# Attention key steps: new repeat cycle for which steps use the single-product ("whole") path and which use the hi/lo ("split") path

A Trainium2 kernel in raw Bass, reviewed for correctness before it was run.

## The reference

~~~python
import numpy as np
import jax
import jax.numpy as jnp
def _softmax(x, axis=-1):
    return jax.nn.softmax(x, axis=axis)
def _gelu(x):
    return jax.nn.gelu(x, approximate=True)
def _silu(x):
    return jax.nn.silu(x)
def _sigmoid(x):
    return jax.nn.sigmoid(x)
def _layernorm(x, axis=-1, eps=1e-05):
    m = jnp.mean(x, axis=axis, keepdims=True)
    v = jnp.var(x, axis=axis, keepdims=True)
    return (x - m) / jnp.sqrt(v + eps)
def _scatter_add(tgt, idx, src, axis=0):
    return tgt.at[idx].add(src)
def _segment_sum(src, seg, n):
    return jax.ops.segment_sum(src, seg, n)
kernel_name = 'mk_macaron_d1_jaxref_r8_023bc1'
def setup_inputs(seed: int=0):
    np.random.seed(seed)
    _w = jnp.asarray
    def _L0_attn_setup():
        import jax, jax.numpy as jnp
        import numpy as np
        KEY_DIM = 16
        key = jax.random.key(seed)
        k1, k2, k3, k4, k5 = jax.random.split(key, 5)
        B, N, D, H, KD, VD = (2, 256, 128, 16, 16, 64)
        return {'x': jax.random.normal(k1, (B, N, D), dtype=jnp.float32), 'query_proj': jax.random.normal(k2, (H, KD, D), dtype=jnp.float32) * 0.02, 'key_proj': jax.random.normal(k3, (H, KD, D), dtype=jnp.float32) * 0.02, 'value_proj': jax.random.normal(k4, (H, VD, D), dtype=jnp.float32) * 0.02, 'output_proj': jax.random.normal(k5, (D, H, VD), dtype=jnp.float32) * 0.02}
    _L0_attn_in = _L0_attn_setup()
    def _L0_ffn_setup():
        import jax, jax.numpy as jnp
        import numpy as np
        NS, L, H = (8, 256, 128)
        M, E, K = (512, 8, 2)
        EPS = 1e-09
        key = jax.random.key(seed)
        ks = jax.random.split(key, 5)
        s = 0.02
        return {'x': jax.random.normal(ks[0], (NS, L, H), jnp.float32), 'Wr': jax.random.normal(ks[1], (H, E), jnp.float32) * s, 'br': jnp.zeros((E,), jnp.float32), 'W1': jax.random.normal(ks[2], (E, H, M), jnp.float32) * s, 'b1': jnp.zeros((E, M), jnp.float32), 'W2': jax.random.normal(ks[3], (E, M, H), jnp.float32) * s, 'b2': jnp.zeros((E, H), jnp.float32)}
    _L0_ffn_in = _L0_ffn_setup()
    _d = {'L0_attn_x': _L0_attn_in['x'], 'L0_attn_query_proj': _L0_attn_in['query_proj'], 'L0_attn_key_proj': _L0_attn_in['key_proj'], 'L0_attn_value_proj': _L0_attn_in['value_proj'], 'L0_attn_output_proj': _L0_attn_in['output_proj'], 'L0_ffn_Wr': _L0_ffn_in['Wr'], 'L0_ffn_br': _L0_ffn_in['br'], 'L0_ffn_W1': _L0_ffn_in['W1'], 'L0_ffn_b1': _L0_ffn_in['b1'], 'L0_ffn_W2': _L0_ffn_in['W2'], 'L0_ffn_b2': _L0_ffn_in['b2']}
    _x0 = _d['L0_attn_x']
    _d['L0_attn_x'] = jax.random.normal(jax.random.fold_in(jax.random.key(seed), 1), (2, 1024, 128), dtype=_x0.dtype)
    del _x0
    return _d
def reference(L0_attn_x, L0_attn_query_proj, L0_attn_key_proj, L0_attn_value_proj, L0_attn_output_proj, L0_ffn_Wr, L0_ffn_br, L0_ffn_W1, L0_ffn_b1, L0_ffn_W2, L0_ffn_b2):
    def _L0_attn_ref(x, query_proj, key_proj, value_proj, output_proj):
        import jax, jax.numpy as jnp
        import numpy as np
        KEY_DIM = 16
        q = jnp.einsum('bnd,hkd->bnhk', x, query_proj)
        k = jnp.einsum('bnd,hkd->bnhk', x, key_proj)
        v = jnp.einsum('bnd,hvd->bnhv', x, value_proj)
        sim = jnp.einsum('bnkh,bmhk->bnhm', q, k)
        scale = jnp.asarray(1.0 / np.sqrt(KEY_DIM), dtype=sim.dtype)
        attn = jax.nn.softmax(sim * scale, axis=1)
        o = jnp.einsum('bnhm,bmhv->bnhv', attn, v)
        return jnp.einsum('bnhv,dhv->bnd', o, output_proj)
    def _L0_ffn_ref(x, Wr, br, W1, b1, W2, b2):
        import jax, jax.numpy as jnp
        import numpy as np
        NS, L, H = (8, 256, 128)
        M, E, K = (512, 8, 2)
        EPS = 1e-09
        ns, seq, h = x.shape
        flat = x.reshape(-1, h)
        logits = flat @ Wr + br
        probs = jax.nn.softmax(logits, axis=-1)
        vals, idx = jax.lax.top_k(probs, K)
        w = vals / (jnp.sum(vals, axis=-1, keepdims=True) + EPS)
        out_acc = jnp.zeros_like(flat)
        weight_acc = jnp.zeros((flat.shape[0],), flat.dtype)
        for e in range(E):
            we = jnp.sum(w * (idx == e), axis=-1)
            hmid = jax.nn.gelu(flat @ W1[e] + b1[e], approximate=False)
            y = hmid @ W2[e] + b2[e]
            out_acc = out_acc + we[:, None] * y
            weight_acc = weight_acc + we
        out = out_acc / (weight_acc[:, None] + EPS)
        return out.reshape(ns, seq, h)
    x = L0_attn_x
    x = x + 0.5 * _L0_ffn_ref(_layernorm(x, axis=-1), L0_ffn_Wr, L0_ffn_br, L0_ffn_W1, L0_ffn_b1, L0_ffn_W2, L0_ffn_b2)
    x = x + _L0_attn_ref(_layernorm(x, axis=-1), L0_attn_query_proj, L0_attn_key_proj, L0_attn_value_proj, L0_attn_output_proj)
    x = x + 0.5 * _L0_ffn_ref(_layernorm(x, axis=-1), L0_ffn_Wr, L0_ffn_br, L0_ffn_W1, L0_ffn_b1, L0_ffn_W2, L0_ffn_b2)
    return x
_drawn_inputs = setup_inputs
def setup_inputs(seed=0):
    import zlib
    import numpy as np
    out = dict(_drawn_inputs(seed))
    spreads = {'L0_ffn_br': (0.0, 0.1), 'L0_ffn_b1': (0.0, 0.469), 'L0_ffn_b2': (0.0, 0.1)}
    factors = {'L0_attn_query_proj': 8.0,
     'L0_attn_key_proj': 8.0,
     'L0_attn_value_proj': 8.0,
     'L0_attn_output_proj': 8.0}
    for name, (base, spread) in spreads.items():
        noise = np.random.default_rng([zlib.crc32(name.encode()), seed]).standard_normal(out[name].shape)
        drawn = base * np.exp(spread * noise) if base else spread * noise
        out[name] = jnp.asarray(drawn.astype(out[name].dtype))
    for name, factor in factors.items():
        out[name] = (out[name] * factor).astype(out[name].dtype)
    return out
~~~

## The kernel before

This version passed the check below.

Parts that the change does not touch are left out, as marked.

~~~python
import concourse.bass as bass
from concourse import mybir
from contextlib import ExitStack
F32 = mybir.dt.float32
F32R = mybir.dt.float32r
ALU = mybir.AluOpType
ACT = mybir.ActivationFunctionType
AX = mybir.AxisListType
P = 128
D = 128
B, N = 2, 1024
TOK = B * N
NT = TOK // P
GR = TOK // 512
TPG = NT // GR
E, M = 8, 512
MC = M // P
H, KD, VD = 16, 16, 64
QUAD = 4
QUADS = H // QUAD
MT = N // P
LN_EPS = 1e-5
EPS = 1e-9
SCALE = float(KD) ** -0.5
PARTS = 4
C_ID, C_PRI = 0, P
C_W = P + E
def macaron_kernel(nc, x, cst, wqk, wv, wo, wr, br, w1, b1, w2, b2, out):
    ctx = ExitStack()
    with ctx:
        def sem(name):
            return ctx.enter_context(nc.semaphore(name))
        def sb(name, shape, dt, stack=ctx):
            return stack.enter_context(nc.sbuf_tensor(name, shape, dt))
        ps = ctx.enter_context(nc.psum_tensor("ps", [P, 8 * 512], F32))
# ... lines 36 to 79 left out
        RING = 4
        att = ExitStack()
        V = sb("V", [P, NT, H * VD], F32, att)
# ... lines 83 to 107 left out
        qkd = nc.dram_tensor("qk_parts", [2, H, 2, KD, TOK], F32, kind="Internal").ap()
        gd = [nc.dram_tensor(f"gates{f}", [P, P], F32, kind="Internal").ap() for f in range(2)]
# ... lines 110 to 240 left out
        SKEW = 3
# ... lines 242 to 323 left out
                    if first and s == 2:
                        pe.wait_ge(F.g, 1)
                        nc.tensor.transpose(bank(7)[:, 0:P], gte[:, :, :].rearrange("p e t -> p (e t)"),
                                            ident).then_inc(F.gT, 1)
                    for mc in range(MC):
                        if not (last and s == 2 * GR - 1):
                            hidden(i, s + 1, mc)
                        if first and s == 3 and mc == 0:
                            pe.wait_ge(F.gTs, 1)
                        output(i, s, mc)
            ffn_units(pe, body)
            pe.wait_ge(F.gelu, GR * E * MC)
            for g in range(GR):
                pe.wait_ge(F.acc, A0 + GR * (E - 1) + g + 1)
                back_pe(pe, F.after, g)
        def ffn_act(act, F):
            act.wait_ge(F.sh, 1)
            nc.scalar.activation(pr[:, :, :], pr[:, :, :], ACT.Exp).then_inc(F.ex, 1)
            def front(i, s):
                u = s // GR % 2
                if s % GR == 0:
                    act.wait_ge(F.b1[u], i * 16 + (s // (2 * GR) + 1) * 16)
                for mc in range(MC):
                    act.wait_ge(F.h, i * 32 + (4 * s + mc + 1))
                    act.wait_ge(F.lo, i * 32 + (4 * s + mc + 1))
                    nc.scalar.activation(hf[:, mc, :], bank(mc), ACT.Gelu,
                                         bias=b1_sb[:, u, mc:mc + 1]).then_inc(F.gelu, 1)
            def back(i, s):
                if next_expert(i, s):
                    u = (s // GR + 1) % 2
                    e = i * 2 + s // GR
                    act.wait_ge(F.y, e * 4 + Y0)
                    act.wait_ge(F.w[u], (i + (s // GR + 1) // 2) * 32 + 32)
                    high_weights(F, u)
            def body(i, first, last):
                for s in range(2 * GR):
                    if not (last and s == 2 * GR - 1):
                        front(i, s + 1)
                    back(i, s)
            front(0, 0)
            ffn_units(act, body)
        def ffn_pool(pool, F):
            nc.gpsimd.memset(acc[:, :], 0.0).then_inc(F.acc0, 1)
            if F.f == 0:
                first_weights_pool(pool, F)
                att_weights_pool(pool)
            def body(i, first, last):
                for s in range(2 * GR):
                    tt = s % GR
                    pool.wait_ge(F.scaled, i * 8 + (s + 1 + S0))
                    a = acc[:, tt * 512:(tt + 1) * 512]
                    nc.gpsimd.tensor_tensor(a, a, ysc[:, s % 2, :], ALU.add).then_inc(F.acc, 1)
                    if tt == GR - 2 and not last:
                        pool.wait_ge(F.whi, i * 2 + (s // GR + 3))
                        low_weights(F, s // GR)
            pool.wait_ge(F.whi, 2)
            low_weights(F, 1)
            pool.wait_ge(F.acc0, 1)
            ffn_units(pool, body)
        def ffn_dve(dve, F):
            dve.wait_ge(F.logit, GR)
            nc.vector.tensor_tensor(pr[:, :, :], bank(5)[:, 0:NT * E].rearrange("p (t e) -> p t e", e=E),
                                    br_sb[:, :].unsqueeze(1).broadcast_to([P, NT, E]), ALU.add).then_inc(F.lg, 1)
            dve.wait_ge(F.lg, 1)
            nc.vector.tensor_reduce(col[:, :], pr[:, :, :], AX.X, ALU.max).then_inc(F.lg, 1)
            dve.wait_ge(F.lg, 2)
            nc.vector.tensor_tensor(pr[:, :, :], pr[:, :, :], col[:, :].unsqueeze(2).broadcast_to([P, NT, E]),
                                    ALU.subtract).then_inc(F.sh, 1)
            nc.vector.memset(mark[:, 0 + 4 * F.f:1 + 4 * F.f], 0.0).then_inc(F.scaled, S0)
            nc.vector.memset(mark[:, 1 + 4 * F.f:2 + 4 * F.f], 0.0).then_inc(F.acc, A0)
            nc.vector.memset(mark[:, 2 + 4 * F.f:3 + 4 * F.f], 0.0).then_inc(F.y, Y0)
            nc.vector.memset(mark[:, 3 + 4 * F.f:4 + 4 * F.f], 0.0).then_inc(F.lo, L0)
            def router():
                count = [0]
                def link(ins):
                    count[0] += 1
                    ins.then_inc(F.chain, 1)
                def linked():
                    dve.wait_ge(F.chain, count[0])
                def over(t):
                    return t.unsqueeze(2).broadcast_to([P, NT, E])
                dve.wait_ge(F.ex, 1)
                link(nc.vector.tensor_reduce(col[:, :], pr[:, :, :], AX.X, ALU.add))
                yield
                linked()
                link(nc.vector.reciprocal(rcol[:, :], col[:, :]))
                yield
                linked()
                link(nc.vector.tensor_tensor(pr[:, :, :], pr[:, :, :], over(rcol[:, :]), ALU.mult))
                for k in range(2):
                    src = (pr, rest)[k]
                    one = pick[:, k, :, :]
                    yield
                    linked()
                    link(nc.vector.tensor_reduce(col[:, :], src[:, :, :], AX.X, ALU.max))
                    yield
                    linked()
                    link(nc.vector.tensor_tensor(one, src[:, :, :], over(col[:, :]), ALU.is_equal))
                    yield
                    linked()
                    link(nc.vector.tensor_tensor(gw[:, :, :], one, priority.unsqueeze(1).broadcast_to([P, NT, E]),
                                                 ALU.mult))
                    yield
                    linked()
                    link(nc.vector.tensor_reduce(col[:, :], gw[:, :, :], AX.X, ALU.max))
                    yield
                    linked()
                    link(nc.vector.tensor_tensor(one, gw[:, :, :], over(col[:, :]), ALU.is_equal))
                    if k == 0:
                        yield
                        linked()
                        link(nc.vector.scalar_tensor_tensor(rest[:, :, :], one, -2.0, pr[:, :, :], ALU.mult, ALU.add))
                yield
                linked()
                link(nc.vector.tensor_tensor(gw[:, :, :], pick[:, 0, :, :], pick[:, 1, :, :], ALU.add))
                yield
                linked()
                link(nc.vector.tensor_tensor(gw[:, :, :], gw[:, :, :], pr[:, :, :], ALU.mult))
                for last in range(2):
                    yield
                    linked()
                    link(nc.vector.tensor_reduce(col[:, :], gw[:, :, :], AX.X, ALU.add))
                    yield
                    linked()
                    link(nc.vector.tensor_scalar(col[:, :], col[:, :], EPS, None, ALU.add))
                    yield
                    linked()
                    link(nc.vector.reciprocal(rcol[:, :], col[:, :]))
                    yield
                    linked()
                    if not last:
                        link(nc.vector.tensor_tensor(gw[:, :, :], gw[:, :, :], over(rcol[:, :]), ALU.mult))
                nc.vector.scalar_tensor_tensor(gte[:, :, :].rearrange("p e t -> p t e"), gw[:, :, :], 0.5,
                                               over(rcol[:, :]), ALU.mult, ALU.mult).then_inc(F.g, 1)
            def front(i, s, gates=iter(())):
                dve.wait_ge(F.y, i * 8 + (s + Y0 - 1))
                for mc in range(MC):
                    dve.wait_ge(F.gelu, i * 32 + (4 * s + mc + 1))
                    nc.vector.tensor_copy(hhi[:, s % 2, mc, :], hf[:, mc, :]).then_inc(F.hi, 1)
                    next(gates, None)
                    dve.wait_ge(F.hi, i * 32 + (4 * s + mc + 1))
                    nc.vector.tensor_tensor(hlo[:, s % 2, mc, :], hf[:, mc, :], hhi[:, s % 2, mc, :].bitcast(F32),
                                            ALU.subtract).then_inc(F.lo, 1)
                    next(gates, None)
            def back(i, s):
                u, tt = s // GR, s % GR
                if tt == 0:
                    dve.wait_ge(F.gb[u], i * 16 + 16)
                dve.wait_ge(F.y, i * 8 + (s + 1 + Y0))
                dve.wait_ge(F.acc, i * 8 + (s + A0 - 1))
                nc.vector.scalar_tensor_tensor(ysc[:, s % 2, :], bank(4 + s % 4), b2_sb[:, bass.ds(i * 2 + u, 1)],
                                               gb[:, u, tt * 512:(tt + 1) * 512], ALU.add,
                                               ALU.mult).then_inc(F.scaled, 1)
            def body(i, first, last):
                for s in range(2 * GR):
                    if not (last and s + SKEW >= 2 * GR):
                        front(i, s + SKEW)
                    back(i, s)
            gates = router()
            for _ in range(3):
                next(gates)
            for s in range(SKEW):
                front(0, s, gates)
            for _ in gates:
                pass
            dve.wait_ge(F.gT, 1)
            nc.vector.tensor_copy(gT[:, :], bank(7)[:, 0:P]).then_inc(F.gTs, 1)
            ffn_units(dve, body)
        s_wv = sem("s_wv")
        s_wqk = sem("s_wqk")
        s_whi = sem("s_whi")
        s_wlo = sem("s_wlo")
        s_qk = sem("s_qk")
        s_qkhi = sem("s_qkhi")
        s_qklo = sem("s_qklo")
        s_st = [sem(f"s_st{u}") for u in range(4)]
        s_v = sem("s_v")
        s_va = sem("s_va")
        s_vq = [sem(f"s_vq{u}") for u in range(2)]
        s_k0 = sem("s_k0")
        s_a0 = sem("s_a0")
        s_pair = [sem(f"s_pair{u}") for u in range(2)]
        s_wo = [sem(f"s_wo{u}") for u in range(2)]
        s_s = sem("s_s")
        s_max = sem("s_max")
        s_exp = sem("s_exp")
        s_hi = sem("s_hi")
        s_lo = sem("s_lo")
        s_rs = sem("s_rs")
        s_vsh = sem("s_vsh")
        s_vsl = sem("s_vsl")
        s_vsn = sem("s_vsn")
        s_av = sem("s_av")
        s_avh = sem("s_avh")
        s_o = sem("s_o")
        s_op = sem("s_op")
        s_sum = sem("s_sum")
        EXP0, LO0, AV0, O0, OP0, SUM0 = 3, RING, 8, 2, 4, 3
        STEPS = 4 * MT
        PST = 2 * MT
        CYCLE = 8
        WHOLE = [1, 4, 6]
        SPLIT = [r for r in range(CYCLE) if r not in WHOLE]
        def step(i, b, s):
            return i * STEPS + (b * QUADS * STEPS + s)
        def kind(s):
            return WHOLE if s % CYCLE in WHOLE else SPLIT
        def is_whole(s):
            return kind(s) is WHOLE
        def nth(i, b, s):
            n, per_quad = len(kind(s)), STEPS // CYCLE * len(kind(s))
            return i * per_quad + (b * QUADS * per_quad + s // CYCLE * n + kind(s).index(s % CYCLE))
        def slot_of(s):
            return nth(0, 0, s) % (2 if is_whole(s) else RING)
        def wait_slot(eng, i, b, s):
            used = s - 1
            while kind(used) is not kind(s) or slot_of(used) != slot_of(s):
                used -= 1
            eng.wait_ge(s_av, step(i, b, used + (AV0 + 1)))
        LEAD = 6
        OUTS = STEPS // MT
        def ring_slot(s):
            r = s % STEPS
            return (r + sum(x < r for x in range(LEAD % MT, STEPS, MT))) % 3
        OUT_SLOT = (LEAD % MT + 1) % 3
        def out_bank(i, b, s):
            very_last = isinstance(i, int) and b == B - 1 and s == STEPS + MT - 1
            return 2 * (ring_slot(STEPS - 1) if very_last else OUT_SLOT)
        def out_number(i, b, s):
            return i * OUTS + (b * QUADS * OUTS + (s + 1) // MT - 2)
        ROTATED = range(MT, STEPS + MT)
        def quads(eng, b, body):
            with eng.Fori(0, QUADS - 1) as i:
                body(i, b)
            body(QUADS - 1, b)
        def placed(i, b, s):
            if s >= STEPS and isinstance(i, int) and i == QUADS - 1:
                i, b, s = 0, b + 1, s - STEPS
            return (i, b, s) if b < B else None
        def head(i, b, h):
            return i * 4 + (b * H + h)
        UNITS = [(what, hg, g) for g in range(GR) for what in range(2) for hg in range(2)]
        def att_sync(sp):
            def load_pair(b, j, u):
                cols = slice(b * N, (b + 1) * N)
                for hh in range(2):
                    for part in range(2):
                        rows = slice(hh * 64 + 2 * part * KD, hh * 64 + 2 * (part + 1) * KD)
                        src = qkd[0, bass.ds(j * 2 + hh, 1), part, :, cols].broadcast_to([2, KD, N])
                        sp.dma_start(qs[rows, u, :].bitcast(F32), src).then_inc(s_pair[u], 16)
                    rows = slice(hh * 64, hh * 64 + PARTS * KD)
                    src = qkd[1, bass.ds(j * 2 + hh, 1), :, :, cols].rearrange("a c k n -> (a c k) n")
                    src = src.unsqueeze(0).broadcast_to([2, 2 * KD, N])
                    sp.dma_start(ks[rows, u, hh, :].bitcast(F32), src).then_inc(s_pair[u], 16)
            def load_wo(j, u):
                for part in range(2):
                    sp.dma_start(wo_sb[part * VD:(part + 1) * VD, 2 * u:2 * u + 2, :],
                                 wo[bass.ds(j * 2, 2), :, :].rearrange("a v d -> v a d")).then_inc(s_wo[u], 16)
            def load_values(b, j, u):
                src = V[:, b * MT:(b + 1) * MT, bass.ds(j * (2 * VD), 2 * VD)]
                sp.dma_start(vq[:, u, :, :], src).then_inc(s_vq[u], 16)
            def stage(n):
                what, hg, g = UNITS[n]
                sp.wait_ge(s_qklo, n + 1)
                rows = slice(hg * 8, hg * 8 + 8)
                for part, st in enumerate((sthi, stlo)):
                    dst = qkd[what, rows, part, :, g * 512:(g + 1) * 512]
                    sp.dma_start(dst, st[:, n % 4, :].bitcast(F32)).then_inc(s_st[n % 4], 16)
            early_units = len(UNITS) * 3 // 4
            for n in range(early_units):
                stage(n)
            for u in range(4):
                sp.wait_ge(s_st[u], 32 * len(UNITS) // B // 4)
            sp.wait_ge(s_k0, 1)
            load_pair(0, 0, 0)
            for n in range(early_units, len(UNITS)):
                stage(n)
            load_pair(0, 1, 1)
            sp.wait_ge(s_va, NT)
            for p in range(2):
                load_values(0, p, p)
            for p in range(2):
                load_wo(p, p)
            for u in range(4):
                sp.wait_ge(s_st[u], 32 * len(UNITS) // 4)
            def body(i, b):
                wrapped = isinstance(i, int)
                if wrapped and b == B - 1:
                    return
                for u in range(2):
                    sp.wait_ge(s_s, step(i, b, (u + 1) * PST))
                    if wrapped:
                        load_pair(b + 1, u, u)
                    else:
                        load_pair(b, i * 2 + (u + 2), u)
                    sp.wait_ge(s_av, step(i, b, (u + 1) * PST + AV0))
                    if wrapped:
                        load_values(b + 1, u, u)
                    else:
                        load_values(b, i * 2 + (u + 2), u)
                for u in range(2):
                    sp.wait_ge(s_op, out_number(i, b, (2 * u + 3) * MT - 1) + (1 + OP0))
                    load_wo(u if wrapped else i * 2 + (u + 2), u)
            for b in range(B):
                quads(sp, b, body)
        def att_pe(pe):
            n = norms[1]
            for g in range(2):
                forward_pe(pe, n, g)
            pe.wait_ge(s_wlo, 2)
            def values(unit):
                t, half = divmod(unit, 2)
                if unit >= 2:
                    pe.wait_ge(s_va, unit - 1)
                w = slice(half * 512, (half + 1) * 512)
                cols = slice(t * P, (t + 1) * P)
                o = bank(4 + unit % 2)
                nc.tensor.matmul(o, xlo[:, cols], wvhi[:, w], start=True, stop=False)
                nc.tensor.matmul(o, xhi[:, cols], wvlo[:, w], start=False, stop=False)
                nc.tensor.matmul(o, xhi[:, cols], wvhi[:, w], start=False, stop=True).then_inc(s_v, 1)
            for u, (what, hg, g) in enumerate(UNITS):
                if what == 0 and hg == 0:
                    pe.wait_ge(n.lo, g + 1)
                if u >= 2:
                    pe.wait_ge(s_qklo, u - 1)
                cols = slice(g * 512, (g + 1) * 512)
                w = slice((what * 2 + hg) * P, (what * 2 + hg + 1) * P)
                o = bank(2 + u % 2)
                nc.tensor.matmul(o, wqklo[:, w], xhi[:, cols], start=True, stop=False)
                nc.tensor.matmul(o, wqkhi[:, w], xlo[:, cols], start=False, stop=False)
                nc.tensor.matmul(o, wqkhi[:, w], xhi[:, cols], start=False, stop=True).then_inc(s_qk, 1)
                values(u)
                if u % 4 == 1 and g < 2:
                    forward_pe(pe, n, g + 2)
            for unit in range(len(UNITS), 2 * NT):
                values(unit)
            pe.wait_ge(s_va, 2 * NT)
            pe.wait_ge(s_qklo, len(UNITS))
            def scores(i, b, s):
                if placed(i, b, s) is None:
                    return
                i, b, s = placed(i, b, s)
                p, r = divmod(s, PST)
                hh, m = divmod(r, MT)
                if r == 0:
                    pe.wait_ge(s_pair[p % 2], i * 96 + ((b * QUADS + p // 2) * 96 + 96))
                behind = (s - LEAD) % MT
                if behind == 3:
                    pe.wait_ge(s_sum, out_number(i, b, s - LEAD - 4) + (1 + SUM0))
                else:
                    back = 2 if behind in (1, 2) else 3
                    pe.wait_ge(s_exp, step(i, b, s + (EXP0 + 1 - back)))
                slot = ring_slot(s)
                for half in range(2):
                    last = nc.tensor.matmul(bank(2 * slot + half), ks[:, p % 2, hh, m * P:(m + 1) * P],
                                            qs[:, p % 2, half * 512:(half + 1) * 512], start=True, stop=True)
                last.then_inc(s_s, 1)
            def products(i, b, s):
                if placed(i, b, s) is None:
                    return
                i, b, s = placed(i, b, s)
                r = s % MT
                if is_whole(s):
                    pe.wait_ge(s_exp, step(i, b, s + (1 + EXP0)))
                    pe.wait_ge(s_vsn, nth(i, b, s) + 1)
                else:
                    pe.wait_ge(s_lo, nth(i, b, s) + (1 + LO0))
                    pe.wait_ge(s_vsl, nth(i, b, s) + 1)
                for half in range(2):
                    cols = slice(half * 512, (half + 1) * 512)
                    if r == 0:
                        pe.wait_ge(s_o, head(i, b, s // MT) * 2 + (half + 1))
                    if is_whole(s):
                        n = slot_of(s)
                        last = nc.tensor.matmul(bank(6 + half)[0:VD, :], vsn[:, n, :], efn[:, n, cols],
                                                start=False, stop=False)
                    else:
                        n = slot_of(s)
                        nc.tensor.matmul(bank(6 + half), vs[:, n, :], elo[:, n, cols], start=(r == 0), stop=False)
                        last = nc.tensor.matmul(bank(6 + half), vs[:, n, :], ehi[:, n, cols],
                                                start=False, stop=(r == MT - 1))
                    if half == 0 and r == MT - 1:
                        last.then_inc(s_avh, 1)
                last.then_inc(s_av, 1)
            def outproj(i, b, s):
                p, half = divmod((s + 1) // MT - 2, 2)
                n = out_number(i, b, s)
                used = s + LEAD - 1
                while placed(i, b, used) is None or 2 * ring_slot(used) != out_bank(i, b, s):
                    used -= 1
                pe.wait_ge(s_exp, step(i, b, used + (1 + EXP0)))
                pe.wait_ge(s_o, head(i, b, 2 * p + 1) * 2 + (half + 1 + O0))
                pe.wait_ge(s_wo[p], i * 32 + (b * QUADS + 1) * 32)
                for hh in range(2):
                    last = nc.tensor.matmul(bank(out_bank(i, b, s)), wo_sb[:, 2 * p + hh, :],
                                            oT[:, 2 * p + hh, half * 512:(half + 1) * 512],
                                            start=(hh == 0), stop=(hh == 1))
                last.then_inc(s_op, 1)
            def pe_step(i, b, s, out):
                if s % MT != 0:
                    scores(i, b, s + LEAD)
                products(i, b, s)
# ... lines 726 to 804 left out
        def att_dve(dve):
# ... lines 806 to 866 left out
            AHEAD = 5
# ... lines 868 to 990 left out
def kernel(L0_attn_x, L0_attn_query_proj, L0_attn_key_proj, L0_attn_value_proj, L0_attn_output_proj,
# ... lines 992 to 1015 left out
    for name, a in arrays.items():
        a = np.ascontiguousarray(a)
        feed[f"in_{name}"] = a
        args.append(nc.dram_tensor(f"in_{name}", a.shape, F32, kind="ExternalInput").ap())
    args.append(nc.dram_tensor("out_0", (B, N, D), F32, kind="ExternalOutput").ap())
# ... lines 1021 to 1023 left out
~~~

## The change

The change lengthens the pattern that assigns attention steps to the two product paths from 8 steps to 16. Five of every 16 steps now take the cheap whole path, where six of 16 did before. The rest keep the hi/lo split, which shifts work between the engines and costs no precision. Slot numbers, semaphore thresholds and slot waits are all derived from `CYCLE`, `WHOLE` and `SPLIT`, so they are meant to follow along.

~~~diff
--- before.py
+++ after.py
@@ -520,10 +520,10 @@
         s_sum = sem("s_sum")
         EXP0, LO0, AV0, O0, OP0, SUM0 = 3, RING, 8, 2, 4, 3
         STEPS = 4 * MT
         PST = 2 * MT
-        CYCLE = 8
-        WHOLE = [1, 4, 6]
+        CYCLE = 16
+        WHOLE = [1, 4, 6, 9, 13]
         SPLIT = [r for r in range(CYCLE) if r not in WHOLE]
         def step(i, b, s):
             return i * STEPS + (b * QUADS * STEPS + s)
         def kind(s):
~~~

## The check

The check is the build for the chip, then a run in the instruction-level simulator with its race detector on. The run must end, and the outputs must be finite and agree with the reference within bounds. The ways it can end:

A. it passes
B. a data race: two accesses to the same memory (SBUF, PSUM or DRAM) that nothing orders, a PSUM bank conflict among them
C. a semaphore race: a wait that different increments can meet, or an increment or clear that is not ordered with a wait and can change what the wait sees
D. deadlock or hang: instructions wait on each other for ever, whether the build finds the cycle, the simulator stops, or the run times out
E. NaN or inf turns up in an output or on the way
F. wrong values: finite, but they differ from the reference by more than the check allows
G. a read of memory that was never written or still holds another tile's data, or an access out of bounds
H. the build refuses the kernel: no space, an operand or instruction that the hardware rules do not allow, or a check of the builder such as low-precision accumulation
I. the chip stops the program with an error

## The review, before the run

**Constants.** `STEPS` = 4·8 = 32. `SPLIT` is now [0,2,3,5,7,8,10,11,12,14,15], 11 residues. Per quad, `nth` counts 2·5 = 10 whole and 2·11 = 22 split steps. The old figures were 12 and 20.

**Semaphore counts: safe.** `nth(i, b, s)` carries `i * per_quad` and `b * QUADS * per_quad`. The thresholds on `s_lo`, `s_vsl` and `s_vsn` therefore grow by 22 or 10 per quad, matching one increment per step. `s_av` and `s_exp` go by `step`, which did not change.

**Accumulation groups: safe.** The `start=(r == 0)` and `stop=(r == MT - 1)` matmuls exist only in the split branch. Residues 0, 7, 8 and 15 are all split, so each head still opens and closes its bank properly.

**Numerics: safe.** More steps use hi/lo, which costs no precision.

**Score banks: safe.** `ring_slot` and `out_bank` do not use `CYCLE`.

**Whole slots: safe.** 10 % 2 = 0, so the two-slot rotation of `efn`/`vsn` closes over a quad. The smallest reuse distance is still 5 steps.

**Split slots: least trusted.** `slot_of(s)` is `nth(0, 0, s) % RING`, with `RING = 4`. It ignores `i` and `b`, because the slot must be static inside `Fori`. That is sound only if the split count per quad is a multiple of 4. It was 20; it is now 22, and 22 % 4 = 2. The rotation no longer closes.

The DVE loop body is rotated: `ROTATED = range(MT, STEPS + MT)`, so one trip of it runs s = 8..39 and the next starts again at 8; ACT and Pool run `range(STEPS)`.
- End of a trip: s = 32, 34, 35, 37, 39 have nth 22..26, slots 2, 3, 0, 1, 2.
- Start of the next trip: s = 8, 10, 11, 12 have nth 5..8, slots 1, 2, 3, 0.

Slot 1 is used at s = 37, which is step 5 of the new quad. It is taken again at step 8, only two split steps later instead of four.

`wait_slot` does not see this. For s = 8 it walks back inside the quad's own numbering, past 7 (slot 0), 5 (slot 3) and 3 (slot 2), to 2 (slot 1). It waits for `s_av >= step(i, b, 2 + 9)`, so products of steps 0..2 are done. Safety needs step 5, threshold `step + 14`.

Nothing else visible supplies that order. PE issues `scores` for step 8 (`s + LEAD`, LEAD = 6) just before `products` of step 2. The exp of step 8 and its hi/lo writes can therefore run before PE's `products(5)` reads `vs[:, 1, :]`, `elo[:, 1, cols]` and `ehi[:, 1, cols]`. The write and the read are unordered.

The batch boundary breaks as well. `placed` maps s = 32 of the last quad to step 0, slot 0. Slot 0 was last used by step 30, but the wait for s = 0 goes back to `used` = -5, which is step 27.

If a producer runs ahead past s = 39, it names step 8 as s = 40, nth 27, slot 3. An engine that names it s = 8 uses slot 1. That would give stale values on top of the race.

**Deadlock.** The shortest split reuse distance falls from 6 to 5 (s = 0, 3, 12, 15). `scores(s+6)` needs at most exp(s+4). With distance 5, that exp waits on `s_lo` for Pool's subtract of step s-1, whose own slot wait needs only products already issued. The whole path had distance 5 before and ran. The DVE ordering around `AHEAD = 5` is not shown, so some risk remains. The faulty waits are too weak, not too strong, which argues against a hang.

**Uninitialised reads.** All four slots are written in the first quad, before the rotation breaks. Shapes and allocations are unchanged.

The race detector should report the split ring's reuse before any output is compared.

Chances: A 4%, B 68%, C 3%, D 8%, E 1%, F 13%, G 2%, H 1%, I 0%.

Forecast: B

## The result

The version failed with a data race.

~~~text
RaceCondition: Single-core race (core 0)
WRITE(ehi) without proper synchronization with prior op READ(ehi) which is Pool instruction #96, but this WRITE is only synchronized with Pool instructions through #94.
Prior Instruction I-902 :  PL TensorTensor wait:S[s_av]>=R[Pool_tmp_899] out=[dt.float32r@elo_set:[[4096, 128], [1, 1024]]] in=[dt.float32@ef_set:[[4096, 128], [1, 1024]], dt.float32@ehi_set:[[4096, 128], [1, 1024]]] op=AluOpType.subtract  update:S[s_lo]++1
Current Instruction I-1899 : ACT Activation wait:S[s_av]>=R[Activation_tmp_1895] out=[dt.float32r@ehi_set:[[4096, 128], [1, 1024]]] in=[dt.float32@ef_set:[[4096, 128], [1, 1024]], 0, 1, 0] func=ActivationFunctionType.Copy  update:S[s_hi]++1
~~~

## The repair

A later version passed the same check. Against the failing version:

~~~diff
--- before.py
+++ after.py
@@ -515,20 +515,20 @@
         s_vsn = sem("s_vsn")
         s_av = sem("s_av")
         s_avh = sem("s_avh")
         s_o = sem("s_o")
         s_op = sem("s_op")
         s_sum = sem("s_sum")
         EXP0, LO0, AV0, O0, OP0, SUM0 = 3, RING, 8, 2, 4, 3
         STEPS = 4 * MT
         PST = 2 * MT
-        CYCLE = 16
-        WHOLE = [1, 4, 6, 9, 13]
+        CYCLE = 4
+        WHOLE = [2]
         SPLIT = [r for r in range(CYCLE) if r not in WHOLE]
         def step(i, b, s):
             return i * STEPS + (b * QUADS * STEPS + s)
         def kind(s):
             return WHOLE if s % CYCLE in WHOLE else SPLIT
         def is_whole(s):
             return kind(s) is WHOLE
         def nth(i, b, s):
             n, per_quad = len(kind(s)), STEPS // CYCLE * len(kind(s))
~~~

## Why

**The fault.** `slot_of` is `nth(0, 0, s) % (2 if is_whole(s) else RING)`. It numbers slots within one quad and drops `i` and `b`. `wait_slot` uses the same numbering to find the previous user of a slot. Both agree with the real order only if the split count per quad is a multiple of `RING = 4` and the whole count is a multiple of 2.

`STEPS` is 4·8 = 32.
- Before: 4·3 = 12 whole and 4·5 = 20 split steps. 20 % 4 = 0.
- After: `CYCLE = 16` and five entries in `WHOLE` give 2·5 = 10 whole and 2·11 = 22 split steps. 22 % 4 = 2.

The split ring is therefore two slots out of phase each time the numbering restarts. `ROTATED = range(MT, STEPS + MT)` makes a DVE trip end at s = 39 and the next one start at s = 8, while ACT and Pool run `range(STEPS)`, so their trips restart at step 0. By the rotated numbering, the end of a trip and the start of the next compare as follows.

| New step | Slot | Real last user | `wait_slot` finds |
|---|---|---|---|
| s = 8 | 1 | s = 37 (step 5) | step 2 |
| s = 10 | 2 | s = 39 (step 7) | step 3 |
| s = 11 | 3 | s = 34 (step 2) | step 5 |
| s = 12 | 0 | s = 35 (step 3) | step 7 |

The waits for s = 8 and s = 10 are too weak. For s = 8 the wait is `s_av >= step + 11`, and safety needs `step + 14`. Where the numbering restarts at step 0 (for ACT and Pool at every trip, and at the batch boundary), step 0 takes slot 0, last used by step 30, but its wait reaches only step 27.

**The message.** The writer is an ACT Copy into `ehi` that waits on `s_av`. The earlier reader is Pool's subtract, which reads `ehi`, writes `elo` and raises `s_lo`. The chain meant to order them is Pool, then `s_lo`, then PE `products`, then `s_av`, then ACT. A wait that reaches only `products(27)` proves Pool's subtracts only through step 27.

Pool runs one instruction per split step, so steps 27, 28 and 30 are three consecutive Pool instructions. That matches "only synchronized with Pool instructions through #94" against a read by "#96" when ACT's Copy is that of step 0 of a new trip: it takes slot 0, which Pool last read at step 30, and its wait reaches only step 27. Such a restart comes at every trip of ACT and Pool and at the batch boundary, so the gap alone does not pick the trip. Both instructions wait on register-held values, which fits the `Fori` body better than the batch boundary, where `i` is a Python int.

**The repair.** `CYCLE = 4` and `WHOLE = [2]` belong together. They give 8·3 = 24 split and 8 whole steps, so 24 % 4 = 0 and 8 % 2 = 0. Step 5 is then nth 4, slot 0, and s = 37 is nth 28, also slot 0. For s = 8, nth is 6 and the slot is 2; the walk reaches s = 3, and the real last user is s = 35, which is that same step 3. Residues 0 and 7 of each head are still split, so the `start` and `stop` matmuls survive.

This is a cure, since the waits now name the true last user. No line of the repair is unrelated. The restriction on the pattern remains unstated in the code shown: any pattern whose split count is not a multiple of 4 would break it again (not run).

**Not settled.** The evidence does not show which trip raised the report. It also does not show whether the outputs would have been wrong, or whether any engine names step 8 as s = 40 and so picks another slot.

## On a chip

Harm is possible: ACT could overwrite `ehi` while Pool is still subtracting it from `ef` or PE is still reading it, which could give finite but wrong products. This rests on the code's weak `s_av` wait and on the Trainium skill page "Trainium Architecture — The Big Picture", which calls unsynchronised access to the same memory by independent engines a real hazard. Nothing shown says how often the timing would make it happen.

## The review in hindsight

The forecast was right. The deciding step was "That is sound only if the split count per quad is a multiple of 4. It was 20; it is now 22, and 22 % 4 = 2." It was followed by the walk of `wait_slot` from s = 8 to step 2, with 11 against the needed 14.

One gap is a reader the review did not name. It named PE's `products(5)` as the unprotected reader, and by the same weak wait that read is unordered. The tool named Pool's subtract, which reads `ehi` earlier in the same chain. `products` waits on `s_lo`, so some producer of `elo` had to read `ehi` before PE did, and where the numbering restarts at step 0 that earlier read loses its order as well. The fault in the slot numbering and the buffer were the same, so the letter did not change.

The claim about stale values if a producer names step 8 as s = 40 depended on lines left out, and the run did not reach that question.

## What to carry to other kernels

When a buffer slot is computed from a position inside a loop body and ignores the trip number, check that the uses per trip are a multiple of the number of slots. Do this again for each path whenever the pattern that divides the steps changes. Semaphore thresholds that scale correctly with the trip do not prove it: here they grew by the right amount while the wait named the wrong earlier user. Work out the last uses of one trip and the first uses of the next side by side, and repeat it where an outer loop restarts the numbering.
